# A change to a kernel

A Trainium2 kernel in raw Bass. Each change is traced through the code before it is run; then its result is given, and at the end why.

## The inputs

The reference program's inputs, by name, type and shape:

~~~text
x: float32 [6250, 128]
src: int32 [106250]
dst: int32 [106250]
edge_attr_3: float32 [106250, 3]
edge_attr_64: float32 [106250, 64]
edge_weight: float32 [106250]
L0_gnn_virt_h: float32 [1, 128]
L0_gnn_virt_edge_index: int32 [2, 1]
L0_gnn_Wq: float32 [128, 128]
L0_gnn_bq: float32 [128]
L0_gnn_Wk: float32 [128, 128]
L0_gnn_bk: float32 [128]
L0_gnn_Wv: float32 [128, 128]
L0_gnn_bv: float32 [128]
L1_gnn_W1n: float32 [128, 128]
L1_gnn_b1n: float32 [128]
L1_gnn_W2n: float32 [128, 128]
L1_gnn_b2n: float32 [128]
L1_gnn_W1e: float32 [64, 128]
L1_gnn_b1e: float32 [128]
L1_gnn_W2e: float32 [128, 128]
L1_gnn_b2e: float32 [128]
L1_gnn_gin_eps: float32 []
L1_gnn_rms_w: float32 [128]
L2_gnn_W_up0: float32 [32, 32]
L2_gnn_W_up1: float32 [32, 32]
L2_gnn_mlp_w0: float32 [8, 64]
L2_gnn_mlp_b0: float32 [64]
L2_gnn_mlp_w1: float32 [64, 64]
L2_gnn_mlp_b1: float32 [64]
L2_gnn_mlp_w2: float32 [64, 128]
L2_gnn_mlp_b2: float32 [128]
L2_gnn_W_out0: float32 [64, 32]
L2_gnn_W_out1: float32 [64, 32]
L3_gnn_W_src: float32 [128, 128]
L3_gnn_b_src: float32 [128]
L3_gnn_W_dst: float32 [128, 128]
L3_gnn_b_dst: float32 [128]
L3_gnn_W_v: float32 [128, 128]
L3_gnn_b_v: float32 [128]
~~~

## The kernel

This version passes the check below. Parts that the changes do not touch are left out, as marked.

~~~python
from contextlib import ExitStack
import concourse.bass as bass
from concourse import mybir
P = 128
N_NODES = 6250
N_EDGES = 106250
D = 128
BLOCK = 4
STREAMS = 4
X_TILES = 12
N_TILES = -(-N_NODES // P)
N_CHUNKS = -(-N_EDGES // P)
GROUP = 4
ROUND = 10
SPAN = 5
N_GROUPS = -(-(N_CHUNKS + N_TILES - 1) // (GROUP * ROUND)) * ROUND
N_ITEMS = GROUP * N_GROUPS
ITEM_TILES = -(-N_ITEMS // P)
ITEMS_PAD = ITEM_TILES * P
N_BLOCKS = -(-N_TILES // BLOCK)
LONG_ROUND, MSG_ROUND = 20, 16
CHUNK_GROUPS = -(-N_CHUNKS // GROUP)
BEHIND = (N_TILES - 1 + GROUP - 1) // GROUP
FULL_TILES = N_NODES // P
REST = N_NODES - FULL_TILES * P
HEADS0, HDIM0 = 8, 16
ED = 64
MUL, NB, RH = 32, 8, 64
SQ3 = 3.0 ** 0.5
AVG = 16.0
FAR = 1 << 20
STEP = 2.0 ** 106
LOW = -3.0e38
LN_EPS = 1e-5
RMS_EPS = 1.1920929e-07
# ... lines 36 to 38 left out
ALU = mybir.AluOpType
ACT = mybir.ActivationFunctionType
AX = mybir.AxisListType
DVE_ENGINE = mybir.EngineType.DVE
PE_ENGINE = mybir.EngineType.PE
SP_ENGINE = mybir.EngineType.SP
ds = bass.ds
HAND_OVER = 0.15
CLIPPED = "the setup clips tiles and chunks to their tables"
# ... lines 48 to 50 left out
W3 = 256
SIDE = 256
ACC_W = 3 * D
class Counter:
    def __init__(self, sem, by=1, base=0):
        self.sem, self.by, self.base, self.at, self.per, self.round = sem, by, base, 0, 0, 0
    def did(self, instruction):
        instruction.then_inc(self.sem, self.by)
        self.at += self.by
        return self, self.at
def wait(engine, *marks):
    last = {}
    for counter, at in marks:
        last[counter] = max(at, last.get(counter, 0))
    for counter, at in last.items():
        engine.wait_ge(counter.sem, counter.round * counter.per + (counter.base + at))
class Phase(ExitStack):
    def __init__(self, nc, tag, earlier):
        super().__init__()
        self.nc, self.tag, self.sems, self.earlier = nc, tag, [], earlier
    def sb(self, name, shape, dt=F32):
        return self.enter_context(self.nc.sbuf_tensor(f"{self.tag}_{name}", shape, dt))
    def sem(self, name):
        self.sems.append(self.nc.alloc_semaphore(f"{self.tag}_{name}"))
        return self.sems[-1]
    def end(self):
        self.earlier.extend(self.sems)
    def clear_earlier(self):
        self.nc.clear_and_free_semaphores(self.earlier)
        self.earlier.clear()
class Group:
    def __init__(self, i, u, per_round=ROUND):
        self.i, self.u, self.n, self.per_round = i, u, i * per_round + u, per_round
        self.r2 = u % 2
        self.old = lambda k: not isinstance(self.n, int) or self.n >= k
    def at(self, k):
        return self.u % k
    def turn(self, k):
        return self.i * (self.per_round // k) + self.u // k
    def upto(self, k):
        return self.i * self.per_round + (self.u + k + 1)
# ... lines 92 to 94 left out
    def step(i, v):
        for lag, fn in stages:
            g = Group(i, v - lag, per_round)
            if isinstance(g.n, int) and not 0 <= g.n < N_GROUPS:
                continue
            fn(g)
# ... lines 101 to 107 left out
def build(nc, a):
    PE, V, A, G, SP = nc.tensor, nc.vector, nc.scalar, nc.gpsimd, nc.sync
    ENGINES = (PE, V, A, G, SP)
    earlier, cleared = [], Counter(nc.alloc_semaphore("cleared"))
    root = ExitStack()
    def dram(name, shape, dt=F32):
        return nc.dram_tensor(name, shape, dt).ap()
    item_rows = dram("item_rows", [3, ITEMS_PAD], I32)
    reset_d = dram("reset_d", [ITEMS_PAD // GROUP, GROUP * P], BF16)
# ... lines 117 to 123 left out
    fsv_t = dram("fsv_t", [N_TILES * P, 2 * D])
    def by_tile(table):
        return table.rearrange("(t p) d -> p t d", p=P)
    def carry(engine, sem):
        engine.sem_inc(sem, 1)
    def sb(ctx, name, shape, dt=F32):
        return ctx.enter_context(nc.sbuf_tensor(name, shape, dt))
# ... lines 131 to 141 left out
    ident = sb(root, "ident", [P, P])
# ... lines 143 to 146 left out
    banks = root.enter_context(nc.psum_tensor("banks", [P, 8, 512], F32))
    bank = [banks[:, i, :] for i in range(8)]
    def side(tiles):
        return acc[:, tiles, SIDE:SIDE + D]
    def vec_row(v):
        return v.rearrange("(a n) -> a n", a=1).to_broadcast([P, v.shape[0]])
    def vec_col(v):
        return v.rearrange("(n a) -> n a", a=1)
    def counters(ctx):
        return lambda name, by=1: Counter(ctx.sem(name), by)
# ... lines 157 to 175 left out
        for lo, sem in zip(range(0, FULL_TILES, X_TILES), loaded_x):
# ... lines 177 to 193 left out
        G.affine_select(out=ident[:], in_=ident[:], compare_op=ALU.not_equal, fill=1.0,
                        base=0, pattern=[[-1, P]], channel_multiplier=1).then_inc(made_ident, 1)
        m_above = g.did(G.affine_select(out=above[:], in_=ones[:], compare_op=ALU.is_gt, fill=0.0,
                                        base=0, pattern=[[1, P]], channel_multiplier=-1))
        cleared = [g.did(G.memset(to[:], 0.0)) for to in (w_up, w_out)]
# ... lines 199 to 209 left out
        count, upto, padding = (sb(ctx, n, [P, ITEM_TILES]) for n in ("count", "upto", "padding"))
# ... lines 211 to 234 left out
        before = sb(ctx, "before", [P, ITEM_TILES])
# ... lines 236 to 267 left out
        for n, slots in enumerate((LONG_ROUND * GROUP, MSG_ROUND * GROUP)):
# ... lines 269 to 352 left out
    def sliced(t, k):
        return t[:, 0:k.size]
    class Stream:
        def __init__(self, ctx, number, n_streams):
            self.ctx, self.number = ctx, number
            self.pe, self.v, self.act, self.g = (Counter(ctx.sem(f"{n}{number}")) for n in ("pe", "v", "act", "g"))
            self.out = Counter(ctx.sem(f"out{number}"), 16)
            self.small = self.sb("small", [P, 5, BLOCK])
            self.stats = self.sb("stats", [P, BLOCK, 6])
            self.mean_var = self.sb("mean_var", [P, BLOCK, 2])
            self.n_banks = 2 if n_streams <= STREAMS else 1
            self.bank = [bank[self.n_banks * number + n % self.n_banks] for n in range(2)]
        def sb(self, name, shape, dt=F32):
            return self.ctx.sb(f"{name}{self.number}", shape, dt)
        def start(self, block):
            self.first = block * BLOCK
            self.size = min(BLOCK, N_TILES - self.first)
            self.own = slice(self.first, self.first + self.size)
            self.last_block = [(c, c.at) for c in (self.pe, self.v, self.act, self.g) if c.at]
            self.last_out = [(self.out, self.out.at)] if self.out.at else []
            self.entered = []
        def enter(self, engine):
            if engine not in self.entered:
                self.entered.append(engine)
                wait(engine, *self.last_block)
        def rows_are_out(self, engine):
            wait(engine, *self.last_out)
        def flat(self, n):
            return self.bank[n][:, 0:self.size * P]
        def wide(self, n):
            return self.flat(n).rearrange("p (t d) -> p t d", d=P)
        def transpose(self, of, to, n, ready=()):
            yield PE, 0.14 * self.size
            self.enter(PE)
            wait(PE, *ready)
            for j in range(self.size):
                m = PE.transpose(self.bank[n][:, j * P:(j + 1) * P], of(j), ident[:])
            m = self.pe.did(m)
            yield A, 0.6
            self.enter(A)
            wait(A, m)
            return self.act.did(A.activation(sliced(to, self), self.wide(n), ACT.Copy))
        def project(self, pairs, n, ready):
            yield PE, 0.25 * self.size * len(pairs)
            wait(PE, *ready)
            for j in range(self.size):
                for k, (xt, w) in enumerate(pairs):
                    m = PE.matmul(self.bank[n][:, j * P:(j + 1) * P], xt[:, j, :], w,
                                  start=(k == 0), stop=(k == len(pairs) - 1))
            return self.pe.did(m)
        def inverse_root(self, of, factor, eps, ready):
            col, root_of = (self.small[:, n, 0:self.size] for n in (0, 1))
            yield V, 0.15
            wait(V, *ready)
            m = self.v.did(V.tensor_scalar(col, of, factor, eps, ALU.mult, ALU.add))
            yield A, 0.25
            self.enter(A)
            wait(A, m)
            m = self.act.did(A.activation(root_of, col, ACT.Sqrt))
            yield V, 0.25
            wait(V, m)
            return self.v.did(V.reciprocal(col, root_of))
# ... lines 415 to 452 left out
            def blocks(k, steps):
                for b in range(k.number, N_BLOCKS, n_streams):
                    k.start(b)
                    yield from steps()
            def age(s):
                return chained[s].first if chained[s] else -1
# ... lines 459 to 477 left out
    def spread(col, width=D):
        return col.unsqueeze(2).to_broadcast([P, col.shape[1], width])
    def tiles_of(row, n):
        return row.unsqueeze(1).to_broadcast([P, n, row.shape[1]])
    def project0():
        loaded_x = [nc.alloc_semaphore(f"loaded_x{n}") for n in range(FULL_TILES // X_TILES + 1)]
        loaded_qkv, made_ident, cleared_x = (nc.alloc_semaphore(n) for n in ("loaded_qkv", "made_ident", "cleared_x"))
# ... lines 485 to 513 left out
            def by_head(t):
                return t.rearrange("p t (h c) -> p t h c", h=HEADS0)
# ... lines 516 to 646 left out
        def guess(n, own):
            return side(own) if n >= 8 else bank[n][:, 0:(own.stop - own.start) * P].rearrange("p (t d) -> p t d", d=P)
# ... lines 649 to 696 left out
                    k.out.did(SP.dma_start(a["out"][FULL_TILES * P:N_NODES, :], y[0:REST, whole, :]))
            return steps
        node_phase("after3", make, 6, inverses)
    class EdgePass:
        def __init__(self, ctx, table, width, sums, slots=ROUND, fixed=(), sels=SPAN, own=0, turns=2, cleared=False,
                     source=src, half=SPAN, groups=N_GROUPS, reuse=ROUND, sel=None,
                     rows=None):
            self.ctx, self.sb, self.sem, self.table, self.sums = ctx, ctx.sb, ctx.sem, table, sums
            self.slots, self.sels, self.width = slots, sels, width
            self.source, self.half, self.groups, self.reuse = source, half, groups, reuse
            self.per_round = 2 * half
            self.rounds = (2 * ROUND // self.per_round, groups // self.per_round)
            self.index_loads = self.rounds[1] - self.rounds[0] + 1
            self.from_ring = self.rounds[0] * self.per_round - half
            self.index = self.sb("index", [P, self.per_round * GROUP], I32)
            self.s_index = [self.sem(f"index{h}") for h in range(2)]
            self.rows = self.sb("rows", [P, slots, GROUP, width + own]) if rows is None else rows
            self.sel = self.sb("sel", [P, sels, GROUP, P]) if sel is None else sel
            self.per_bank = next(n for n in (4, 2, 1) if n * sums <= 512)
            self.turns = min(turns, self.per_bank)
            self.s_rows = [self.sem(f"rows{u}") for u in range(slots)]
            self.s_sel = self.sem("sel")
            self.s_sums = [self.sem(f"sums{k}") for k in range(GROUP // self.per_bank)]
            self.s_added = [self.sem(f"added{i}") for i in range(GROUP)]
            self.s_load = self.sem("load")
            self.s_carry = self.sem("carry")
            self.zeroed = self.sem("zeroed")
            for to, of in fixed:
                SP.dma_start(to, of).then_inc(self.s_load, 16)
            self.loads = 16 * len(fixed)
            self.cleared = cleared
            if not cleared:
                V.memset(acc[:, :, 0:sums], 0.0).then_inc(self.zeroed, 1)
            if fixed:
                for e in (PE, V, A):
                    e.wait_ge(self.s_load, self.loads)
        def indices(self, g):
            if g.u % self.half or not g.old(self.from_ring - self.half):
                return
            if isinstance(g.n, int) and g.n + self.half >= self.groups:
                return
            other = (g.u // self.half + 1) % 2
            half = self.half * GROUP
            if g.old(1):
                self.have_rows(SP, Group(g.i, g.u - 1, self.per_round))
            SP.dma_start(self.index[:, other * half:(other + 1) * half],
                         self.source[:, ds((g.n + self.half) * GROUP, half)]).then_inc(self.s_index[other], 16)
        def gather(self, g, s_free):
            if isinstance(g.n, int) and g.n >= self.groups:
                return
            self.indices(g)
            u = g.at(self.slots)
            h = g.u // self.half % 2
            from_ring = g.old(self.from_ring)
            if g.u % self.half == 0 and from_ring:
                G.wait_ge(self.s_index[h], (g.turn(self.per_round) - self.rounds[0] + 1 + h) * 16)
            if g.old(self.slots):
                G.wait_ge(s_free, g.upto(-self.reuse))
            carry(G, self.s_carry)
            for i in range(GROUP):
                at = (g.u % self.per_round) * GROUP + i
                index = self.index[:, at:at + 1] if from_ring else self.source[:, g.n * GROUP + i:g.n * GROUP + i + 1]
                G.indirect_dma_start(out=self.rows[:, u, i, 0:self.width], out_offset=None, in_=self.table,
                                     in_offset=bass.IndirectOffsetOnAxis(ap=index, axis=0)
                                     ).then_inc(self.s_rows[u], 16)
        def row(self, g):
            return self.rows[:, g.at(self.slots)]
        def place_of_sel(self, g):
            return self.sel[:, g.at(self.sels)]
        def have_rows(self, engine, g):
            engine.wait_ge(self.s_rows[g.at(self.slots)], (g.turn(self.slots) + 1) * 64)
        def summed(self, engine, g, k):
            engine.wait_ge(self.s_sums[-1], g.upto(k))
        def select(self, g, iota):
            if g.old(self.sels):
                self.summed(V, g, -self.sels)
            V.tensor_tensor(self.place_of_sel(g),
                            iota.unsqueeze(1).to_broadcast([P, GROUP, P]),
                            local[:, ds(g.n * GROUP, GROUP)].unsqueeze(2).to_broadcast([P, GROUP, P]),
                            ALU.is_equal).then_inc(self.s_sel, 1)
        def selector(self, in_place=False):
            away = None if in_place else self.sb("away", [P, GROUP, P])
            s_away = self.sem("away")
            def distance(g):
                if in_place and g.old(self.sels):
                    self.summed(A, g, -self.sels)
                if g.old(1):
                    A.wait_ge(self.s_sel, g.upto(-1))
                    carry(A, self.s_carry)
                to = self.place_of_sel(g) if in_place else away
                for i in range(GROUP):
                    m = A.activation(to[:, i, :], node_iota[:], ACT.Abs,
                                     bias=local[:, ds(g.n * GROUP + i, 1)], scale=-1.0)
                m.then_inc(s_away, 1)
            def at_zero(g):
                A.wait_ge(s_away, g.upto(0))
                if not in_place and g.old(self.sels):
                    self.summed(A, g, -self.sels)
                A.activation(self.place_of_sel(g), self.place_of_sel(g) if in_place else away[:], ACT.Relu, bias=ones_col[:], scale=-1.0
                             ).then_inc(self.s_sel, 1)
            return distance, at_zero
        def place(self, g, i):
            if self.per_bank == 1:
                return i, 0
            return GROUP // self.per_bank * g.at(self.turns) + i // self.per_bank, i % self.per_bank * self.sums
        def scatter(self, g, parts, items=range(GROUP)):
            for i in items:
                n_bank, col = self.place(g, i)
                if i % self.per_bank == 0 and g.old(self.turns):
                    PE.wait_ge(self.s_added[i + self.per_bank - 1], g.upto(-self.turns))
                for at, rows in parts(i):
                    m = PE.matmul(bank[n_bank][:, col + at:col + at + rows.shape[1]], self.place_of_sel(g)[:, i, :],
                                  rows, start=True, stop=True)
                if (i + 1) % self.per_bank == 0:
                    m.then_inc(self.s_sums[i // self.per_bank], 1)
        def add(self, i, s_scaled=None):
            def stage(g):
                if i == 0 and s_scaled is None:
                    self.tiles_to = self.tiles(g, DVE_ENGINE)
                n_bank, col = self.place(g, i)
                if i % self.per_bank == 0:
                    V.wait_ge(self.s_sums[i // self.per_bank], g.upto(0))
                if i:
                    V.wait_ge(self.s_added[i - 1], g.upto(0))
                elif s_scaled is not None:
                    V.wait_ge(s_scaled, g.upto(0))
                elif g.old(1):
                    V.wait_ge(self.s_added[GROUP - 1], g.upto(-1))
                elif not self.cleared:
                    V.wait_ge(self.zeroed, 1)
                to = acc[:, ds(self.tiles_to[i], 1), 0:self.sums]
                V.tensor_tensor(to, to, bank[n_bank][:, col:col + self.sums].unsqueeze(1), ALU.add
                                ).then_inc(self.s_added[i], 1)
            return stage
        def tiles(self, g, engine):
            _, tiles = nc.values_load_multi_w_load_instructions(
                tile_of[0:1, ds(g.n * GROUP, GROUP)], engines=(engine,), min_val=0, max_val=N_TILES - 1,
                skip_runtime_bounds_check_because=CLIPPED)
            return tiles
        def run(self, stages, stored=()):
            pipeline(nc, stages, self.per_round, self.rounds)
            self.ctx.clear_earlier()
            cleared.did(G.drain())
            for e in ENGINES:
                for sem, count in stored:
                    e.wait_ge(sem, count)
                e.wait_ge(self.s_index[0], self.index_loads * 16)
                e.wait_ge(cleared.sem, cleared.at)
                e.wait_ge(self.s_added[GROUP - 1], N_GROUPS)
                carry(e, self.s_carry)
            self.ctx.end()
    def quad(b, width=P):
        return bank[b][:, 0:GROUP * width].rearrange("p (i d) -> p i d", i=GROUP)
    def of_chunks(stage):
        return lambda g: None if isinstance(g.n, int) and g.n >= CHUNK_GROUPS else stage(g)
    def edges0():
        with Phase(nc, "e0", earlier) as ctx:
            ps = EdgePass(ctx, kv_t, 2 * D, W0)
            B_Q, B_S = (4, 5), (6, 7)
# ... lines 856 to 858 left out
            msg = ps.sb("msg", [P, SPAN, GROUP, W0])
# ... lines 860 to 866 left out
            distance, at_zero = ps.selector()
            V.tensor_scalar(minus_node[:], node_step[:], -1.0 / STEP, None, ALU.mult).then_inc(ready, 1)
            A.wait_ge(ready, 1)
            V.memset(msg[:, :, :, W0 - 1], 1.0).then_inc(ones, 1)
            PE.wait_ge(ones, 1)
            def gather(g):
                ps.gather(g, s_msg)
                if g.old(SPAN):
                    SP.wait_ge(s_apart, g.upto(-SPAN))
                SP.dma_start(near[:, g.at(SPAN)].rearrange("p i e -> p (i e)"),
                             near_d[ds(g.n, 1), :].to_broadcast([P, GROUP * (P + 1)])).then_inc(s_near[g.at(SPAN)], 16)
            def turn(g):
                A.wait_ge(s_near[g.at(SPAN)], (g.turn(SPAN) + 1) * 16)
                if g.old(1):
                    A.wait_ge(s_t, g.upto(-1))
                A.activation(apart[:], near[:, g.at(SPAN), :, 1:], ACT.Abs, bias=minus_node[:], scale=1.0 / STEP
                             ).then_inc(s_apart, 1)
                A.wait_ge(s_apart, g.upto(0))
                if g.old(2):
                    A.wait_ge(s_q, g.upto(-2))
                    A.wait_ge(s_kept[g.r2], g.turn(2) * 16)
                A.activation(sel_t[:, g.r2], apart[:], ACT.Relu, bias=ones_col[:], scale=-1.0).then_inc(s_t, 1)
            def keep(g):
                SP.wait_ge(s_t, g.upto(0))
                SP.dma_start(sel_d[ds(g.n, 1), :, :].rearrange("g p e -> (g p) e"),
                             sel_t[:, g.r2].rearrange("p i e -> p (i e)")).then_inc(s_kept[g.r2], 16)
            def queries_to_edges(g):
                tiles = ps.tiles(g, PE_ENGINE)
                PE.wait_ge(s_t, g.upto(0))
                if g.old(2):
                    PE.wait_ge(s_prod, g.upto(-2))
                for i in range(GROUP):
                    m = PE.matmul(bank[B_Q[g.r2]][:, i * P:(i + 1) * P], sel_t[:, g.r2, i, :],
                                  side(ds(tiles[i], 1)).rearrange("p a d -> p (a d)"),
                                  start=True, stop=True)
                m.then_inc(s_q, 1)
            def products(g):
                ps.have_rows(V, g)
                V.wait_ge(s_q, g.upto(0))
                if g.old(1):
                    V.wait_ge(s_dots, g.upto(-1))
                V.tensor_tensor(prod[:], ps.row(g)[:, :, 0:D], quad(B_Q[g.r2]), ALU.mult
                                ).then_inc(s_prod, 1)
            def dot(g):
                V.wait_ge(s_prod, g.upto(0))
                if g.old(1):
                    V.wait_ge(s_clip, g.upto(-1))
                V.tensor_reduce(dots[:], prod[:].rearrange("p i (h c) -> p (i h) c", c=HDIM0), AX.X, ALU.add
                                ).then_inc(s_dots, 1)
# ... lines 916 to 928 left out
            def scores(g):
                return bank[B_S[g.r2]][:, 0:GROUP * HEADS0].rearrange("p (i h) -> p i h", i=GROUP)
            def message(g):
                V.wait_ge(s_score, g.upto(0))
                V.tensor_tensor(msg[:, g.at(SPAN), :, 0:D].rearrange("p i (h c) -> p i h c", c=HDIM0),
                                ps.row(g)[:, :, D:2 * D].rearrange("p i (h c) -> p i h c", c=HDIM0),
                                scores(g).unsqueeze(3).to_broadcast([P, GROUP, HEADS0, HDIM0]),
                                ALU.mult).then_inc(s_msg, 1)
            def sums(g):
                PE.wait_ge(s_msg, g.upto(0))
                PE.wait_ge(ps.s_sel, g.upto(0))
                ps.scatter(g, lambda i: [(0, msg[:, g.at(SPAN), i, :])])
# ... lines 941 to 952 left out
            def load_weights(g):
                if isinstance(g.n, int):
                    for to, of in loads[2 * g.n:2 * g.n + 2]:
                        SP.dma_start(to, of).then_inc(s_w, 16)
# ... lines 957 to 972 left out
    def edges1():
        with Phase(nc, "e1", earlier) as ctx:
            w1 = ctx.sb("w1", [ED + 1, D])
            slot_of = ctx.sb("slot", [1, ITEMS_PAD], I32)
            ATTRS = 4
# ... lines 978 to 989 left out
            B_H, B_IOTA = (4, 5), 7
# ... lines 991 to 995 left out
            def select(g):
                ps.select(g, bank[B_IOTA][:, 0:P])
            def gather(g):
                ps.gather(g, ps.s_sums[-1])
            def load_attr(g):
                u = g.at(ATTRS)
                if g.old(ATTRS):
                    SP.wait_ge(s_h, g.upto(-ATTRS))
                n = min(GROUP, N_CHUNKS - g.n * GROUP) if isinstance(g.n, int) else GROUP
                SP.dma_start(attr[0:ED, u, 0:n, :], a["attr_rows"][ds(g.n * GROUP, n), :, :].rearrange("c k e -> k c e")
                             ).then_inc(s_attr[u], 16)
            def hidden(g):
                PE.wait_ge(s_attr[g.at(ATTRS)], (g.turn(ATTRS) + 1) * 16)
                if g.old(2):
                    PE.wait_ge(s_relu, g.upto(-2))
                for i in range(GROUP):
                    m = PE.matmul(bank[B_H[g.r2]][:, i * P:(i + 1) * P], attr[:, g.at(ATTRS), i, :], w1[:],
                                  start=True, stop=True)
                m.then_inc(s_h, 1)
            def weighted(g):
                A.wait_ge(s_h, g.upto(0))
                ps.have_rows(A, g)
                for i in range(GROUP):
                    m = A.activation(ps.row(g)[:, i, D + 1:], bank[B_H[g.r2]][:, i * P:(i + 1) * P], ACT.Relu,
                                     scale=ps.row(g)[:, i, 0:1])
                m.then_inc(s_relu, 1)
            def sums(g):
                _, slots = nc.values_load_multi_w_load_instructions(
                    slot_of[0:1, ds(g.n * GROUP, GROUP)], engines=(PE_ENGINE,), min_val=0,
                    max_val=LONG_ROUND * GROUP - 1, skip_runtime_bounds_check_because=CLIPPED)
                PE.wait_ge(s_relu, min(g.upto(0), CHUNK_GROUPS) if isinstance(g.n, int) else g.upto(0))
                PE.wait_ge(ps.s_sel, g.upto(0))
                rows = ps.rows[:].rearrange("p s i d -> p (s i) d")
                ps.scatter(g, lambda i: [(0, rows[:, ds(slots[i], 1), 1:].rearrange("p a d -> p (a d)"))])
# ... lines 1030 to 1087 left out
    def edges2():
        with Phase(nc, "e2", earlier) as ctx:
# ... lines 1090 to 1111 left out
            EMBS = 2
# ... lines 1113 to 1115 left out
            msg = ps.sb("msg", [P, MSG_ROUND, GROUP, W2])
            s_emb = [ps.sem(f"emb{n}") for n in range(EMBS)]
            s_h1, s_silu1, s_h2, s_silu2, s_w = (ps.sem(n) for n in ("h1", "silu1", "h2", "silu2", "w"))
            s_by_s, s_u_c, s_u, s_msg, ones = (ps.sem(n) for n in ("by_s", "u_c", "u", "msg", "ones"))
            B_H, B_W = (4, 5), (6, 7)
            distance, at_zero = ps.selector(in_place=True)
            V.memset(h2[RH:RH + 1, :, :], 1.0).then_inc(ones, 1)
            PE.wait_ge(ones, 1)
            def gather(g):
                ps.gather(g, s_msg)
            def load_emb(g):
                if g.old(EMBS):
                    SP.wait_ge(s_h1, g.upto(-EMBS))
                SP.dma_start(emb[:, g.at(EMBS), :],
                             emb_d[ds(g.n * 2, 2), :, :, :].rearrange("a j b e -> (a j) (b e)")
                             ).then_inc(s_emb[g.at(EMBS)], 16)
            def hidden_bank(g, layer):
                return bank[B_H[g.r2]][:, layer * 2 * P:(layer + 1) * 2 * P]
            def hidden1(g):
                PE.wait_ge(s_emb[g.at(EMBS)], (g.turn(EMBS) + 1) * 16)
                if g.old(2):
                    PE.wait_ge(s_silu1, g.upto(-2))
                if g.old(4):
                    PE.wait_ge(s_silu2, g.upto(-4))
                PE.matmul(hidden_bank(g, 0), w0, emb[:, g.at(EMBS), :], start=True, stop=True
                          ).then_inc(s_h1, 1)
            def silu1(g):
                A.wait_ge(s_h1, g.upto(0))
                if g.old(2):
                    A.wait_ge(s_h2, g.upto(-2))
                A.activation(h1[:, g.r2, :], hidden_bank(g, 0), ACT.Silu, bias=b0[:]).then_inc(s_silu1, 1)
            def hidden2(g):
                PE.wait_ge(s_silu1, g.upto(0))
                if g.old(2):
                    PE.wait_ge(s_silu2, g.upto(-2))
                PE.matmul(hidden_bank(g, 1), w1[:], h1[:, g.r2, :], start=True, stop=True).then_inc(s_h2, 1)
            def silu2(g):
                A.wait_ge(s_h2, g.upto(0))
                if g.old(2):
                    A.wait_ge(s_w, g.upto(-2))
                for h in range(2):
                    units = slice(h * RH, (h + 1) * RH)
                    m = A.activation(h2[0:RH, g.r2, h * 2 * P:(h + 1) * 2 * P], hidden_bank(g, 1)[units, :], ACT.Silu,
                                     bias=b1[units, :])
                m.then_inc(s_silu2, 1)
            def weights(g):
                PE.wait_ge(s_silu2, g.upto(0))
                if g.old(2):
                    PE.wait_ge(s_msg, g.upto(-2))
                for i in range(GROUP):
                    m = PE.matmul(bank[B_W[g.r2]][:, i * P:(i + 1) * P], h2[:, g.r2, i * P:(i + 1) * P], w2,
                                  start=True, stop=True)
                m.then_inc(s_w, 1)
            def scalars(g):
                return ps.row(g)[:, :, 0:MUL]
            def vectors(g):
                return ps.row(g)[:, :, MUL:].rearrange("p i (c k) -> p i c k", c=3)
            def direction(g):
                return rhat[:, ds(g.n * GROUP, GROUP), :].unsqueeze(3).to_broadcast([P, GROUP, 3, MUL])
            def three(t):
                return t.unsqueeze(2).to_broadcast([P, GROUP, 3, MUL])
            def message(g):
                return msg[:, g.at(MSG_ROUND)]
            def by_direction(g):
                ps.have_rows(V, g)
                if g.old(1):
                    V.wait_ge(s_u, g.upto(-1))
                V.tensor_tensor(u_c, vectors(g), direction(g), ALU.mult).then_inc(s_u_c, 1)
            def by_scalars(g):
                V.wait_ge(s_w, g.upto(0))
                if g.old(1):
                    V.wait_ge(s_msg, g.upto(-1))
                if g.old(MSG_ROUND):
                    ps.summed(V, g, BEHIND - MSG_ROUND)
                V.tensor_tensor(message(g)[:, :, 0:MUL], quad(B_W[g.r2])[:, :, 0:MUL], scalars(g), ALU.mult)
                V.tensor_tensor(by_s, quad(B_W[g.r2])[:, :, MUL:2 * MUL], scalars(g), ALU.mult
                                ).then_inc(s_by_s, 1)
            def dot(g):
                V.wait_ge(s_u_c, g.upto(0))
                if g.old(1):
                    V.wait_ge(s_msg, g.upto(-1))
                V.tensor_reduce(u, u_c.rearrange("p i c k -> p i k c"), AX.X, ALU.add).then_inc(s_u, 1)
            def by_c(g):
                return message(g)[:, :, 2 * MUL:W2].rearrange("p i (c s k) -> p i c s k", c=3, s=2)
            def m1(g):
                V.wait_ge(s_by_s, g.upto(0))
                V.tensor_tensor(by_c(g)[:, :, :, 0, :], three(by_s), direction(g), ALU.mult)
            def m2(g):
                V.tensor_tensor(by_c(g)[:, :, :, 1, :], three(quad(B_W[g.r2])[:, :, 2 * MUL:3 * MUL]), vectors(g),
                                ALU.mult)
            def m3(g):
                V.wait_ge(s_u, g.upto(0))
                V.tensor_tensor(message(g)[:, :, MUL:2 * MUL], quad(B_W[g.r2])[:, :, 3 * MUL:], u, ALU.mult
                                ).then_inc(s_msg, 1)
            def sums(g):
                _, slots = nc.values_load_multi_w_load_instructions(
                    slot_of[0:1, ds(g.n * GROUP, GROUP)], engines=(PE_ENGINE,), min_val=0,
                    max_val=MSG_ROUND * GROUP - 1, skip_runtime_bounds_check_because=CLIPPED)
                PE.wait_ge(s_msg, min(g.upto(0), CHUNK_GROUPS) if isinstance(g.n, int) else g.upto(0))
                PE.wait_ge(ps.s_sel, g.upto(0))
                rows = msg[:].rearrange("p s i d -> p (s i) d")
                ps.scatter(g, lambda i: [(0, rows[:, ds(slots[i], 1), :].rearrange("p a d -> p (a d)"))])
            ps.run([(0, of_chunks(load_emb)), (4, of_chunks(gather)), (1, of_chunks(hidden1)), (3, of_chunks(hidden2)),
                    (5, of_chunks(weights)), (7, sums), (2, of_chunks(silu1)), (4, of_chunks(silu2)), (5, distance),
                    (5, at_zero), (6, of_chunks(by_direction)), (6, of_chunks(by_scalars)), (6, of_chunks(dot)),
                    (8, ps.add(0)), (6, of_chunks(m1)), (8, ps.add(1)), (6, of_chunks(m2)), (8, ps.add(2)),
                    (6, of_chunks(m3)), (8, ps.add(3))])
    def edges3():
        with Phase(nc, "e3", earlier) as ctx:
            ps = EdgePass(ctx, fsv_t, 2 * D, W3, sels=2, turns=1, cleared=True)
            EDGES = GROUP * P
            far = ps.sb("far", [P, 2, GROUP, P])
            logit = ps.sb("logit", [P, SPAN, EDGES])
            resets = ps.sb("resets", [1, 2, EDGES], BF16)
            ones_row = ps.sb("ones_row", [1, P], BF16)
            top = ps.sb("top", [P, SPAN, EDGES])
            sel_t = ps.sb("sel_t", [P, SPAN, GROUP, P])
            rise, shrink = ps.sb("rise", [P, 1]), ps.sb("shrink", [P, 2])
            at_first = ps.sb("at_first", [P, 2, P])
            firsts, others = ps.sb("firsts", [P, N_GROUPS]), ps.sb("others", [P, N_GROUPS])
            first_row = top[0:1, 0, 0:N_GROUPS]
            first_b = ps.sb("first_b", [1, N_GROUPS], BF16)
            s_resets, s_far = ([ps.sem(f"{n}{u}") for u in range(2)] for n in ("resets", "far"))
            s_t = [ps.sem(f"t{u}") for u in range(SPAN)]
            s_a, s_taken, s_l, s_r, s_run, s_top, s_d, s_exp, s_msg = (
                ps.sem(n) for n in ("a", "taken", "l", "r", "run", "top", "d", "exp", "msg"))
            s_rise, s_shrink, s_gap, s_first, s_f, s_scaled, start, s_heads, spread_heads, s_below = (
                ps.sem(n) for n in ("rise", "shrink", "gap", "first", "f", "scaled", "start", "heads", "spread_heads", "below"))
            B_A, B_D, B_R, B_F = (2, 3), (4, 5), 6, 7
            distance, at_zero = ps.selector()
            V.memset(top[:, SPAN - 1, :], LOW).then_inc(start, 1)
            V.memset(ones_row[:], 1.0).then_inc(start, 1)
            for e in (V, A, PE):
                e.wait_ge(start, 2)
            with nc.allow_non_contiguous_dma(reason="one number of each group, once"):
                SP.dma_start(first_row, near_d[0:N_GROUPS, 1:2].rearrange("g a -> a g")).then_inc(s_heads, 16)
            V.wait_ge(s_heads, 16)
            V.tensor_copy(first_b[:], first_row).then_inc(start, 1)
            PE.wait_ge(start, 3)
            PE.matmul(bank[B_F][:, 0:N_GROUPS], ones_row[:], first_b[:], start=True, stop=True).then_inc(spread_heads, 1)
            V.wait_ge(spread_heads, 1)
            V.tensor_scalar(firsts[:], bank[B_F][:, 0:N_GROUPS], 1.0 / STEP, None, ALU.mult).then_inc(start, 1)
            V.tensor_scalar(others[:], bank[B_F][:, 0:N_GROUPS], node_step[:], None, ALU.not_equal).then_inc(start, 1)
            for e in (V, A, PE):
                e.wait_ge(start, 5)
            def gather(g):
                if g.old(SPAN):
                    SP.wait_ge(s_a, g.upto(-SPAN))
                SP.dma_start(sel_t[:, g.at(SPAN)].rearrange("p i e -> p (i e)"),
                             sel_d[ds(g.n, 1), :, :].rearrange("g p e -> (g p) e")).then_inc(s_t[g.at(SPAN)], 16)
                ps.gather(g, ps.s_sums[-1])
            def load_far(g):
                tiles = ps.tiles(g, SP_ENGINE)
                if g.old(2):
                    SP.wait_ge(s_a, g.upto(-2))
                for i in range(GROUP):
                    SP.dma_start(far[:, g.r2, i, :], side(ds(tiles[i], 1)).rearrange("p a d -> p (a d)")
                                 ).then_inc(s_far[g.r2], 16)
            def load_resets(g):
                if g.old(2):
                    SP.wait_ge(s_r, g.upto(-2))
                SP.dma_start(resets[:, g.r2, :], reset_d[ds(g.n, 1), :]).then_inc(s_resets[g.r2], 16)
            def both_ends(g):
                ps.have_rows(PE, g)
                PE.wait_ge(s_t[g.at(SPAN)], (g.turn(SPAN) + 1) * 16)
                PE.wait_ge(s_far[g.r2], (g.turn(2) + 1) * 64)
                if g.old(2):
                    PE.wait_ge(s_l, g.upto(-2))
                for i in range(GROUP):
                    PE.matmul(bank[B_A[g.r2]][:, i * P:(i + 1) * P], ps.row(g)[:, i, 0:D], ident[:],
                              start=(i == 0), stop=False, is_transpose=True)
                for i in range(GROUP):
                    m = PE.matmul(bank[B_A[g.r2]][:, i * P:(i + 1) * P], far[:, g.r2, i, :],
                                  sel_t[:, g.at(SPAN), i, :], start=False, stop=(i == GROUP - 1))
                m.then_inc(s_a, 1)
            def take(g):
                A.wait_ge(s_a, g.upto(0))
                if g.old(SPAN):
                    A.wait_ge(s_d, g.upto(-SPAN))
                A.activation(logit[:, g.at(SPAN), :], bank[B_A[g.r2]], ACT.Copy).then_inc(s_taken, 1)
            def leaky(g):
                V.wait_ge(s_taken, g.upto(0))
                V.scalar_tensor_tensor(out=logit[:, g.at(SPAN), :], in0=bank[B_A[g.r2]], scalar=0.2,
                                       in1=logit[:, g.at(SPAN), :], op0=ALU.mult, op1=ALU.max).then_inc(s_l, 1)
            def spread_resets(g):
                PE.wait_ge(s_resets[g.r2], (g.turn(2) + 1) * 16)
                if g.old(1):
                    PE.wait_ge(s_top, g.upto(-1))
                PE.matmul(bank[B_R], ones_row[:], resets[:, g.r2, :], start=True, stop=True).then_inc(s_r, 1)
            def top_before(g):
                return top[:, (g.u - 1) % SPAN, EDGES - 1:EDGES]
            def forward(g):
                V.wait_ge(s_l, g.upto(0))
                V.wait_ge(s_r, g.upto(0))
                if g.old(1):
                    V.wait_ge(s_top, g.upto(-1))
                if g.old(SPAN):
                    V.wait_ge(s_d, g.upto(-SPAN))
                    V.wait_ge(s_rise, g.upto(1 - SPAN))
                V.tensor_tensor_scan(top[:, g.at(SPAN), :], bank[B_R], logit[:, g.at(SPAN), :],
                                     top_before(g), ALU.add, ALU.max).then_inc(s_run, 1)
            def backward(g):
                V.wait_ge(s_run, g.upto(0))
                back = top[:, g.at(SPAN), EDGES - 2::-1]
                V.tensor_tensor_scan(back, bank[B_R][:, EDGES - 1:0:-1], back, top[:, g.at(SPAN), EDGES - 1:EDGES],
                                     ALU.add, ALU.max).then_inc(s_top, 1)
            def below(g):
                V.wait_ge(s_top, g.upto(0))
                V.tensor_tensor(logit[:, g.at(SPAN), :], logit[:, g.at(SPAN), :], top[:, g.at(SPAN), :], ALU.subtract
                                ).then_inc(s_below, 1)
            def shrinks(g):
                A.wait_ge(s_top, g.upto(0))
                if g.old(1):
                    A.wait_ge(s_shrink, g.upto(-1))
                A.activation(rise[:], top_before(g), ACT.Relu, bias=top[:, g.at(SPAN), 0:1], scale=-1.0).then_inc(s_rise, 1)
                A.wait_ge(s_rise, g.upto(0))
                if g.old(2):
                    A.wait_ge(s_first, g.upto(-2))
                A.activation(shrink[:, g.r2:g.r2 + 1], rise[:], ACT.Exp, scale=-1.0).then_inc(s_shrink, 1)
            def at_firsts(g):
                if g.old(2):
                    A.wait_ge(s_f, g.upto(-2))
                A.activation(at_first[:, g.r2, :], node_iota[:], ACT.Abs, bias=firsts[:, ds(g.n, 1)], scale=-1.0
                             ).then_inc(s_gap, 1)
                A.wait_ge(s_gap, g.upto(0))
                A.wait_ge(s_shrink, g.upto(0))
                A.activation(at_first[:, g.r2, :], at_first[:, g.r2, :], ACT.Relu, bias=shrink[:, g.r2:g.r2 + 1], scale=-1.0
                             ).then_inc(s_first, 1)
            def factors(g):
                PE.wait_ge(s_first, g.upto(0))
                if g.old(1):
                    PE.wait_ge(s_scaled, g.upto(-1))
                PE.transpose(bank[B_F][:, 0:D], at_first[:, g.r2, :], ident[:]).then_inc(s_f, 1)
            def scaled(g):
                ps.tiles_to = ps.tiles(g, DVE_ENGINE)
                V.wait_ge(s_f, g.upto(0))
                if g.old(1):
                    V.wait_ge(ps.s_added[GROUP - 1], g.upto(-1))
                to = acc[:, ds(ps.tiles_to[0], 1), 0:W3].rearrange("p a (k d) -> p (a k) d", k=2)
                V.scalar_tensor_tensor(out=to, in0=bank[B_F][:, 0:D].unsqueeze(1).to_broadcast([P, 2, D]),
                                       scalar=others[:, ds(g.n, 1)], in1=to, op0=ALU.add, op1=ALU.mult
                                       ).then_inc(s_scaled, 1)
            def below_top(g):
                PE.wait_ge(s_below, g.upto(0))
                if g.old(2):
                    PE.wait_ge(s_msg, g.upto(-2))
                for i in range(GROUP):
                    m = PE.transpose(bank[B_D[g.r2]][:, i * P:(i + 1) * P], logit[:, g.at(SPAN), i * P:(i + 1) * P], ident[:])
                m.then_inc(s_d, 1)
            def exps(g):
                A.wait_ge(s_d, g.upto(0))
                A.activation(ps.row(g)[:, :, 0:D], quad(B_D[g.r2]), ACT.Exp)
                A.activation(bank[B_D[g.r2]], bank[B_D[g.r2]], ACT.Exp).then_inc(s_exp, 1)
            def message(g):
                V.wait_ge(s_exp, g.upto(0))
                values = ps.row(g)[:, :, D:2 * D]
                V.tensor_tensor(values, values, quad(B_D[g.r2]), ALU.mult).then_inc(s_msg, 1)
            def sums_a(g):
                PE.wait_ge(ps.s_sel, g.upto(0))
                PE.wait_ge(s_msg, g.upto(0))
                ps.scatter(g, lambda i: [(0, ps.row(g)[:, i, :])], (0, 1))
            def sums_b(g):
                ps.scatter(g, lambda i: [(0, ps.row(g)[:, i, :])], (2, 3))
            ps.run([(0, gather), (0, load_far), (1, load_resets),
                    (4, below_top), (1, both_ends), (5, factors), (5, sums_a), (2, spread_resets), (5, sums_b),
                    (5, distance), (2, take), (4, shrinks), (5, at_zero), (4, at_firsts), (4, exps),
                    (3, leaky), (6, scaled), (5, message), (6, ps.add(0, s_scaled)), (3, forward), (6, ps.add(1)),
                    (3, backward), (6, ps.add(2)), (3, below), (6, ps.add(3))])
    with root:
        project0()
        edges0()
# ... lines 1387 to 1393 left out
_WEIGHTS = ["L0_gnn_Wq", "L0_gnn_bq", "L0_gnn_Wk", "L0_gnn_bk", "L0_gnn_Wv", "L0_gnn_bv",
# ... lines 1395 to 1398 left out
def kernel(**inputs):
# ... lines 1400 to 1405 left out
    def chunks(v, fill):
        v = np.concatenate([v, np.full((pad,) + v.shape[1:], fill, v.dtype)])
        return v.reshape((N_CHUNKS, P) + v.shape[1:])
# ... lines 1409 to 1424 left out
    aps = {name: nc.dram_tensor(f"in_{name}", v.shape, _mybir.dt.from_np(v.dtype), kind="ExternalInput").ap()
           for name, v in arrays.items()}
    aps["out"] = nc.dram_tensor("out_x", (N_NODES, D), F32, kind="ExternalOutput").ap()
# ... lines 1428 to 1431 left out
~~~

## The check

Each version is built for the chip and then run in the instruction-level simulator with its race detector on. The run must end, and the outputs must be finite and agree with the reference within bounds. A version can fail by a data race, a semaphore race, a deadlock, NaN or inf, wrong values, a read of memory that it has not written, or a refusal by the build. The simulator fills memory that was never written with NaN and refuses most reads of bytes that still belong to an earlier tile.

## Change 1, to the kernel above

~~~diff
--- before.py
+++ after.py
@@ -19,6 +19,7 @@
 ITEMS_PAD = ITEM_TILES * P
 N_BLOCKS = -(-N_TILES // BLOCK)
 LONG_ROUND, MSG_ROUND = 20, 16
+LEAD0, LEAD2 = 7, 6
 CHUNK_GROUPS = -(-N_CHUNKS // GROUP)
 BEHIND = (N_TILES - 1 + GROUP - 1) // GROUP
 FULL_TILES = N_NODES // P
@@ -700,9 +701,9 @@
     class EdgePass:
         def __init__(self, ctx, table, width, sums, slots=ROUND, fixed=(), sels=SPAN, own=0, turns=2, cleared=False,
                      source=src, half=SPAN, groups=N_GROUPS, reuse=ROUND, sel=None,
-                     rows=None):
+                     rows=None, first_banks=()):
             self.ctx, self.sb, self.sem, self.table, self.sums = ctx, ctx.sb, ctx.sem, table, sums
-            self.slots, self.sels, self.width = slots, sels, width
+            self.slots, self.sels, self.width, self.first_banks = slots, sels, width, first_banks
             self.source, self.half, self.groups, self.reuse = source, half, groups, reuse
             self.per_round = 2 * half
             self.rounds = (2 * ROUND // self.per_round, groups // self.per_round)
@@ -741,7 +742,7 @@
                 self.have_rows(SP, Group(g.i, g.u - 1, self.per_round))
             SP.dma_start(self.index[:, other * half:(other + 1) * half],
                          self.source[:, ds((g.n + self.half) * GROUP, half)]).then_inc(self.s_index[other], 16)
-        def gather(self, g, s_free):
+        def gather(self, g, s_free, s_ahead=None, lead=0):
             if isinstance(g.n, int) and g.n >= self.groups:
                 return
             self.indices(g)
@@ -752,6 +753,8 @@
                 G.wait_ge(self.s_index[h], (g.turn(self.per_round) - self.rounds[0] + 1 + h) * 16)
             if g.old(self.slots):
                 G.wait_ge(s_free, g.upto(-self.reuse))
+            if s_ahead is not None and g.old(lead):
+                G.wait_ge(s_ahead, g.upto(-lead))
             carry(G, self.s_carry)
             for i in range(GROUP):
                 at = (g.u % self.per_round) * GROUP + i
@@ -796,14 +799,17 @@
                              ).then_inc(self.s_sel, 1)
             return distance, at_zero
         def place(self, g, i):
+            if self.first_banks:
+                return (self.first_banks[g.r2], 1)[i // self.per_bank], i % self.per_bank * self.sums
             if self.per_bank == 1:
                 return i, 0
             return GROUP // self.per_bank * g.at(self.turns) + i // self.per_bank, i % self.per_bank * self.sums
         def scatter(self, g, parts, items=range(GROUP)):
             for i in items:
                 n_bank, col = self.place(g, i)
-                if i % self.per_bank == 0 and g.old(self.turns):
-                    PE.wait_ge(self.s_added[i + self.per_bank - 1], g.upto(-self.turns))
+                turns = 2 if self.first_banks and i < self.per_bank else self.turns
+                if i % self.per_bank == 0 and g.old(turns):
+                    PE.wait_ge(self.s_added[i + self.per_bank - 1], g.upto(-turns))
                 for at, rows in parts(i):
                     m = PE.matmul(bank[n_bank][:, col + at:col + at + rows.shape[1]], self.place_of_sel(g)[:, i, :],
                                   rows, start=True, stop=True)
@@ -870,7 +876,7 @@
             V.memset(msg[:, :, :, W0 - 1], 1.0).then_inc(ones, 1)
             PE.wait_ge(ones, 1)
             def gather(g):
-                ps.gather(g, s_msg)
+                ps.gather(g, s_msg, s_q, LEAD0)
                 if g.old(SPAN):
                     SP.wait_ge(s_apart, g.upto(-SPAN))
                 SP.dma_start(near[:, g.at(SPAN)].rearrange("p i e -> p (i e)"),
@@ -1122,7 +1128,7 @@
             V.memset(h2[RH:RH + 1, :, :], 1.0).then_inc(ones, 1)
             PE.wait_ge(ones, 1)
             def gather(g):
-                ps.gather(g, s_msg)
+                ps.gather(g, s_msg, s_w, LEAD2)
             def load_emb(g):
                 if g.old(EMBS):
                     SP.wait_ge(s_h1, g.upto(-EMBS))
@@ -1222,11 +1228,11 @@
                     (6, of_chunks(m3)), (8, ps.add(3))])
     def edges3():
         with Phase(nc, "e3", earlier) as ctx:
-            ps = EdgePass(ctx, fsv_t, 2 * D, W3, sels=2, turns=1, cleared=True)
+            ps = EdgePass(ctx, fsv_t, 2 * D, W3, sels=2, turns=1, cleared=True, first_banks=(0, 6))
             EDGES = GROUP * P
             far = ps.sb("far", [P, 2, GROUP, P])
             logit = ps.sb("logit", [P, SPAN, EDGES])
-            resets = ps.sb("resets", [1, 2, EDGES], BF16)
+            resets = ps.sb("resets", [P, 2, EDGES], BF16)
             ones_row = ps.sb("ones_row", [1, P], BF16)
             top = ps.sb("top", [P, SPAN, EDGES])
             sel_t = ps.sb("sel_t", [P, SPAN, GROUP, P])
@@ -1237,11 +1243,11 @@
             first_b = ps.sb("first_b", [1, N_GROUPS], BF16)
             s_resets, s_far = ([ps.sem(f"{n}{u}") for u in range(2)] for n in ("resets", "far"))
             s_t = [ps.sem(f"t{u}") for u in range(SPAN)]
-            s_a, s_taken, s_l, s_r, s_run, s_top, s_d, s_exp, s_msg = (
-                ps.sem(n) for n in ("a", "taken", "l", "r", "run", "top", "d", "exp", "msg"))
-            s_rise, s_shrink, s_gap, s_first, s_f, s_scaled, start, s_heads, spread_heads, s_below = (
-                ps.sem(n) for n in ("rise", "shrink", "gap", "first", "f", "scaled", "start", "heads", "spread_heads", "below"))
-            B_A, B_D, B_R, B_F = (2, 3), (4, 5), 6, 7
+            s_a, s_taken, s_l, s_run, s_top, s_below, s_d, s_exp, s_msg = (
+                ps.sem(n) for n in ("a", "taken", "l", "run", "top", "below", "d", "exp", "msg"))
+            s_rise, s_shrink, s_gap, s_first, s_f, s_scaled, start, s_heads, spread_heads = (
+                ps.sem(n) for n in ("rise", "shrink", "gap", "first", "f", "scaled", "start", "heads", "spread_heads"))
+            B_A, B_D, B_F = (2, 3), (4, 5), 7
             distance, at_zero = ps.selector()
             V.memset(top[:, SPAN - 1, :], LOW).then_inc(start, 1)
             V.memset(ones_row[:], 1.0).then_inc(start, 1)
@@ -1273,8 +1279,9 @@
                                  ).then_inc(s_far[g.r2], 16)
             def load_resets(g):
                 if g.old(2):
-                    SP.wait_ge(s_r, g.upto(-2))
-                SP.dma_start(resets[:, g.r2, :], reset_d[ds(g.n, 1), :]).then_inc(s_resets[g.r2], 16)
+                    SP.wait_ge(s_top, g.upto(-2))
+                SP.dma_start(resets[:, g.r2, :], reset_d[ds(g.n, 1), :].to_broadcast([P, EDGES])
+                             ).then_inc(s_resets[g.r2], 16)
             def both_ends(g):
                 ps.have_rows(PE, g)
                 PE.wait_ge(s_t[g.at(SPAN)], (g.turn(SPAN) + 1) * 16)
@@ -1297,27 +1304,22 @@
                 V.wait_ge(s_taken, g.upto(0))
                 V.scalar_tensor_tensor(out=logit[:, g.at(SPAN), :], in0=bank[B_A[g.r2]], scalar=0.2,
                                        in1=logit[:, g.at(SPAN), :], op0=ALU.mult, op1=ALU.max).then_inc(s_l, 1)
-            def spread_resets(g):
-                PE.wait_ge(s_resets[g.r2], (g.turn(2) + 1) * 16)
-                if g.old(1):
-                    PE.wait_ge(s_top, g.upto(-1))
-                PE.matmul(bank[B_R], ones_row[:], resets[:, g.r2, :], start=True, stop=True).then_inc(s_r, 1)
             def top_before(g):
                 return top[:, (g.u - 1) % SPAN, EDGES - 1:EDGES]
             def forward(g):
                 V.wait_ge(s_l, g.upto(0))
-                V.wait_ge(s_r, g.upto(0))
+                V.wait_ge(s_resets[g.r2], (g.turn(2) + 1) * 16)
                 if g.old(1):
                     V.wait_ge(s_top, g.upto(-1))
                 if g.old(SPAN):
                     V.wait_ge(s_d, g.upto(-SPAN))
                     V.wait_ge(s_rise, g.upto(1 - SPAN))
-                V.tensor_tensor_scan(top[:, g.at(SPAN), :], bank[B_R], logit[:, g.at(SPAN), :],
+                V.tensor_tensor_scan(top[:, g.at(SPAN), :], resets[:, g.r2, :], logit[:, g.at(SPAN), :],
                                      top_before(g), ALU.add, ALU.max).then_inc(s_run, 1)
             def backward(g):
                 V.wait_ge(s_run, g.upto(0))
                 back = top[:, g.at(SPAN), EDGES - 2::-1]
-                V.tensor_tensor_scan(back, bank[B_R][:, EDGES - 1:0:-1], back, top[:, g.at(SPAN), EDGES - 1:EDGES],
+                V.tensor_tensor_scan(back, resets[:, g.r2, EDGES - 1:0:-1], back, top[:, g.at(SPAN), EDGES - 1:EDGES],
                                      ALU.add, ALU.max).then_inc(s_top, 1)
             def below(g):
                 V.wait_ge(s_top, g.upto(0))
@@ -1341,18 +1343,20 @@
                 A.wait_ge(s_shrink, g.upto(0))
                 A.activation(at_first[:, g.r2, :], at_first[:, g.r2, :], ACT.Relu, bias=shrink[:, g.r2:g.r2 + 1], scale=-1.0
                              ).then_inc(s_first, 1)
+            def factor(g):
+                return bank[B_F][:, g.r2 * D:(g.r2 + 1) * D]
             def factors(g):
                 PE.wait_ge(s_first, g.upto(0))
-                if g.old(1):
-                    PE.wait_ge(s_scaled, g.upto(-1))
-                PE.transpose(bank[B_F][:, 0:D], at_first[:, g.r2, :], ident[:]).then_inc(s_f, 1)
+                if g.old(2):
+                    PE.wait_ge(s_scaled, g.upto(-2))
+                PE.transpose(factor(g), at_first[:, g.r2, :], ident[:]).then_inc(s_f, 1)
             def scaled(g):
                 ps.tiles_to = ps.tiles(g, DVE_ENGINE)
                 V.wait_ge(s_f, g.upto(0))
                 if g.old(1):
                     V.wait_ge(ps.s_added[GROUP - 1], g.upto(-1))
                 to = acc[:, ds(ps.tiles_to[0], 1), 0:W3].rearrange("p a (k d) -> p (a k) d", k=2)
-                V.scalar_tensor_tensor(out=to, in0=bank[B_F][:, 0:D].unsqueeze(1).to_broadcast([P, 2, D]),
+                V.scalar_tensor_tensor(out=to, in0=factor(g).unsqueeze(1).to_broadcast([P, 2, D]),
                                        scalar=others[:, ds(g.n, 1)], in1=to, op0=ALU.add, op1=ALU.mult
                                        ).then_inc(s_scaled, 1)
             def below_top(g):
@@ -1377,7 +1381,7 @@
             def sums_b(g):
                 ps.scatter(g, lambda i: [(0, ps.row(g)[:, i, :])], (2, 3))
             ps.run([(0, gather), (0, load_far), (1, load_resets),
-                    (4, below_top), (1, both_ends), (5, factors), (5, sums_a), (2, spread_resets), (5, sums_b),
+                    (4, below_top), (1, both_ends), (5, factors), (5, sums_a), (5, sums_b),
                     (5, distance), (2, take), (4, shrinks), (5, at_zero), (4, at_firsts), (4, exps),
                     (3, leaky), (6, scaled), (5, message), (6, ps.add(0, s_scaled)), (3, forward), (6, ps.add(1)),
                     (3, backward), (6, ps.add(2)), (3, below), (6, ps.add(3))])
~~~

### Trace

1. The diff, in order.
   - `LEAD0, LEAD2 = 7, 6`: constants.
   - `EdgePass`: new `first_banks`.
   - `gather`: optional GpSimd wait on `s_ahead`.
   - `place`/`scatter`: items 0 and 1 go to `first_banks[g.r2]`, items 2 and 3 to bank 1. The first pair then waits two groups back.
   - `edges0`/`edges2` gathers: extra waits on `s_q` and `s_w`.
   - `edges3`: `first_banks=(0, 6)`; `resets` becomes [P, 2, 512] BF16, filled by a broadcast DMA. `s_r`, `B_R` and `spread_resets` are gone, and both scans read `resets` from SBUF.
   - `factor(g)`: bank 7, columns `g.r2 * D` to `(g.r2 + 1) * D`. `factors` waits for `s_scaled` of g-2 instead of g-1.
   - Stage list: `spread_resets` removed.

2. Can the gather leads deadlock? In `edges2`, `gather` has lag 4 and `weights` lag 5. gather(g) is issued at step g+4 and waits for `s_w` at `upto(-6)`, which is weights(g-6) of step g-1. That matmul needs `s_silu2` of g-6 and `s_msg` of g-8, and the message needs only rows of g-8, gathered earlier. For g = 6 the wait is for 1, which weights(0) gives. Nothing loops. In `edges0` gather(7) waits for queries_to_edges(0), which needs `s_t` of group 0. The stage list there is left out, so its lag is not judged. The printed waits reach seven groups back.

3. Is the resets broadcast legal and sized? `reset_d[ds(g.n, 1), :]` is [1, 512] and becomes [P, 512], the form already used for `near_d`. A [1, ...] tile and a [P, ...] tile take the same bytes per partition (2 × 512 × 2 = 2048), so space does not grow. All 128 partitions of the slot are written by the DMA before the scans, because `forward` waits `s_resets[g.r2]` at `(g.turn(2) + 1) * 16`: g = 0 gives 16 on semaphore 0, g = 1 gives 16 on semaphore 1, g = 2 gives 32 on semaphore 0. Closed.

4. Can a reload overwrite resets in use? load_resets(2) waits `s_top` for `upto(-2)` = 1, which is backward(0), the last reader of slot 0. forward(0) precedes it through `s_run`. The same wait puts load 0's sixteen increments ahead of load 2's on the shared semaphore, so no mixed count arises.

5. Could SP hang on `s_top`? At step v SP waits in load_resets(v-1) for backward(v-3), which VectorE issues at step v. Ahead of it in that queue stand leaky(v-3), scaled(v-6), message(v-5), add0(v-6), forward(v-3) and add1(v-6). They need PE and ScalarE work of step v-1 or earlier, which uses far and sel_t up to v-2 and resets up to v-3. SP issued all of that before. No cycle.

6. Are the scan operands right? `resets` is SBUF, starts at partition 0 like `logit` and `top`, and the reverse slice 511..1 matches the old one on `bank[B_R]`. The old matmul with a row of ones reproduced each bf16 number, so values agree. The new pairs of SBUF inputs share a start quadrant, which the Trainium skill's Vector engine page asks for.

7. Which protections left with `spread_resets`? Its `s_top` wait at g-1 guarded bank 6 against the scans, and the scans no longer use that bank. Its `s_resets` wait moved to `forward`.

8. Banks 0, 6 and 1. `sums` = 256 gives `per_bank` = 2, and the columns are 0 and 256. sums_a(0) takes bank 0, sums_a(1) bank 6; sums_a(2) takes bank 0 after `s_added[1]` >= 1, that is after add(0) and add(1) of group 0 have read it. `per_round` is 10, so `r2` follows parity across rounds, and `add` calls the same `place`. Bank 1 still waits `s_added[3]` of g-1. Each matmul has `start=True, stop=True`, so the shared bits of one bank do no harm. Closed.

9. Bank 7. `factors(g)` writes columns 0-127 for even g and 128-255 for odd g. Bytes are safe: slot reuse waits `s_scaled` at g-2. But both halves are 512-byte parts of one 2 KiB bank, on the same 128 partitions. The Trainium skill's PSUM page says that TensorE writing while VectorE reads the same bank and quadrant collides even at disjoint columns, so guarding must be by bank. Does anything still order factors(g) against scaled(g-1)?

10. The removed line was the direct one. For indirect ones, g = 10. On PE, step 15 issues below_top(11), both_ends(14), factors(10). VectorE step 15 issues leaky(12), scaled(9), message(10).
   - below_top(11) waits `s_below` of 11 and `s_msg` of 9: both VectorE step 14, before scaled(9).
   - both_ends(14) waits `s_l` of 12: leaky(12), directly ahead of scaled(9) in the VectorE order. Its far tiles wait `s_a` of 12, its sel_t `s_a` of 9.
   - factors(10) waits `s_first` of 10, from at_firsts(10), which waits `s_f` of 8 and `s_shrink` of 10, hence `s_top` of 10 (VectorE step 13). It also waits `s_scaled` of 8.
   - Earlier on PE, sums_b(9) waits `s_added[3]` of 8, and sums_a(9) `s_added[1]` of 7. at_zero(9) on ScalarE waits for sums_b(7).
   None reaches scaled(9).

11. The other direction: scaled(9) waits `s_f` of 9 and `s_added[3]` of 8, not factors(10). So the transpose into bank 7 columns 0-127 and the VectorE read of columns 128-255 are unordered, from g = 1 to the last group. Elsewhere a wait serves exactly this: `hidden1` waits `s_silu2` at g-4 although it writes only the other half of that bank.

12. Does timing hide it? After leaky(12) both queues are free: scaled(9) may run at once, while PE first has eight matmuls of both_ends(14). An actual overlap is thus not certain, but no wait prevents it if scaled(9) is held by its table loads or by add(3) of group 8.

13. Weighing. The resets, the leads and banks 0, 6 and 1 close by their waits. The one open place is bank 7, where `factors(g)` and `scaled(g-1)` have lost their order. Forecast: a PSUM bank conflict between TensorE and VectorE in `edges3`, reported as a data race. The remaining doubt is whether the detector judges by order or by actual overlap.

Verdict before the run: it fails with a data race (chance of passing: 30 in 100).

### Result

The version failed with a data race.

~~~text
PsumBankConflict: PSUM bank conflict (core 0): PE WRITE(banks) and the earlier DVE READ(banks) both use PSUM bank 7, partitions 0-31, and nothing orders them: the earlier instruction is DVE instruction #6224 and engine PE is only synchronized with DVE instructions through #6223.
Prior Instruction I-25240 : DVE TensorScalarPtr out=[dt.float32@acc_set:R[DVE_tmp_25238][[18816, 128], [1, 256]]] in=[dt.float32@banks_set+3584:[[4096, 128], [0, 2], [1, 128]], dt.float32@e3_others_set:[[220, 128], [1, 1]], dt.float32@acc_set:R[DVE_tmp_25238][[18816, 128], [1, 256]]] op0=AluOpType.add reverse0=False op1=AluOpType.mult reverse1=False apply_transpose=False is_tensor_scalar_addr=False is_scalar_tensor_tensor=True is_tensor_tensor_scan=False negate_second_output=False  update:S[e3_scaled]++1
Current Instruction I-25190 :  PE Matmult wait:S[e3_first]>=2 out=[dt.float32@banks_set+3712:[[4096, 128], [1, 128]]] in=[dt.float32@ident_set:[[128, 128], [1, 128]], dt.float32@e3_at_first_set+128:[[256, 128], [1, 128]]] start_tensor_calc=True stop_tensor_calc=True is_transpose=True tile_size=(128, 128) tile_position=(0, 0)  update:S[e3_f]++1
~~~

## Trying a fix

Steps 9 to 11 found it. PE's `e3_first` >= 2 marks `factors(1)`, writing at `banks_set+3712`, bank 7 columns 128-255; DVE #6224 is `scaled(0)`, reading columns 0-127 at +3584. PE reaches only #6223. No bank is spare, so `factors` needs the g-1 wait.

~~~diff
--- before.py
+++ after.py
@@ -1348,6 +1348,6 @@
             def factors(g):
                 PE.wait_ge(s_first, g.upto(0))
-                if g.old(2):
-                    PE.wait_ge(s_scaled, g.upto(-2))
+                if g.old(1):
+                    PE.wait_ge(s_scaled, g.upto(-1))
                 PE.transpose(factor(g), at_first[:, g.r2, :], ident[:]).then_inc(s_f, 1)
             def scaled(g):
~~~

`factors(1)` now waits for `s_scaled` >= 1, so the read by `scaled(0)` ends before the write; later groups follow alike. At step g+5 `scaled(g-1)` needs `factors(g-1)` and the adds of g-2, all issued a step earlier on PE, so no cycle appears. Banks 0, 6 and 1 and both reset slots keep their waits. Left-out lines, the `edges0` lead among them, and a hidden second fault are the remaining doubt. Chance of passing: 88 in 100.

The patched version passed the check.

The run confirms that the g-1 wait cures the bank 7 race, and the check found no other fault; the patched version was not run on a chip. It gives up overlapping `factors(g)` with `scaled(g-1)`, so the column halves remain without their purpose. The forecast's "all issued a step earlier on PE" is false: VectorE issues the adds of g-2. "`factors` needs the g-1 wait" overstates: a g-1 wait on `s_added[0]` would also order them.

## Why change 1 failed

The deciding rule is from the Trainium skill's PSUM page: guard PSUM by bank and quadrant, not by address, since accesses to disjoint columns still collide. Before the change the guard was `PE.wait_ge(s_scaled, g.upto(-1))` under `if g.old(1)`. On a chip the same page gives PSUM_COLLISION and mostly wrong data for the colliding read when the two accesses overlap. How often they would overlap was not measured.

The trace in hindsight. The forecast was right, and for the right cause. Steps 9 to 11 decided it.

Step 12 is partly false: "held by its table loads or by add(3) of group 8". `add(3)` of group 8 cannot hold `scaled(9)` while PE goes on to `factors(10)`, because `sums_b(9)`, earlier on PE than `factors(10)`, waits for `s_added[3]` of group 8, as step 10 itself records.

The result settles step 13's doubt: the message objects that "nothing orders them", without asking for an actual overlap. The lag of `queries_to_edges` in step 2 stayed on left-out lines; the patched version does not alter those gathers, and it passed.

To carry over. When a PSUM buffer is doubled by splitting one bank into column halves, check that any two accesses to that bank by different engines in the same quadrant are still ordered, in either direction, by a direct wait or through other waits; disjoint columns do not replace that order.
